# A change to a kernel

A Trainium2 kernel in raw Bass. Each change is traced through the code before it is run; then its result is given, and at the end why.

## The inputs

From the reference program:

~~~python
kernel_name = 'mk_cond_resid_d4_seqx_r4_f61d52'
~~~

The reference program's inputs, by name, type and shape:

~~~text
x: float32 [8, 256, 512]
cond_2048: float32 [8, 512]
L0_cond_Wq: float32 [256, 256]
L0_cond_Wk: float32 [256, 256]
L0_cond_Wv: float32 [256, 256]
L0_cond_b: float32 [1]
L1_cond_W_emb: float32 [512, 1024]
L1_cond_b_emb: float32 [1024]
L1_cond_g_norm: float32 [512]
L1_cond_W_qkv: float32 [512, 1536]
L1_cond_g_q: float32 [32]
L1_cond_g_k: float32 [32]
L1_cond_W_out: float32 [512, 512]
L2_cond_W_ih: float32 [512, 1536]
L2_cond_W_hh: float32 [512, 1536]
L2_cond_b_ih: float32 [1536]
L2_cond_b_hh: float32 [1536]
L3_cond_rms_weight: float32 [512]
L3_cond_Wk: float32 [512, 512]
L3_cond_Wo: float32 [512, 512]
L3_cond_ln_gamma: float32 [512]
L3_cond_ln_beta: float32 [512]
~~~

## The kernel

This version passes the check below. Parts that the changes do not touch are left out, as marked.

~~~python
from contextlib import ExitStack
import numpy as np
import concourse.bass as bass
from concourse import mybir
F32 = mybir.dt.float32
F16 = mybir.dt.float16
ALU = mybir.AluOpType
ACT = mybir.ActivationFunctionType
AX = mybir.AxisListType
P = 128
B, N, D = 8, 256, 512
H = 16
DH0 = N // H
DH1 = D // H
NC, DC = N // P, D // P
G = H // 4
MC = 3 * DC
NB = 8
TB = N // NB
EPS = 1e-6
QS = 32.0
LOGIT0 = 1.0 / (QS * QS * DH0 ** 0.5)
LOGIT1 = 1.0 / (QS * QS * DH1 ** 0.5)
ROW = 4096.0
MASKED = 60000.0
HS = 2.0 ** 11
WS = 2.0 ** 10
GS = HS * WS
IS = 2.0 ** 6
def build(nc, x, cond, Wq0, Wk0, Wv0, b0, W_emb, b_emb, g_norm, W_qkv, g_q, g_k, W_out,
          W_ih, W_hh, b_ih, b_hh, rms_w, Wk3, Wo3, gamma, beta, out):
    top = ExitStack()
    with top:
        def sem(name):
            return top.enter_context(nc.semaphore(name))
        def sb(ctx, name, shape, dt=F32):
            return ctx.enter_context(nc.sbuf_tensor(name, shape, dt))
        def scratch(name, shape, dt):
            return nc.dram_tensor(name, shape, dt, kind="Internal").ap()
# ... lines 40 to 42 left out
        pA, pB, pC, pD = [top.enter_context(nc.psum_tensor(f"bank_pair_{n}", [P, 2, 512], F32)) for n in "ABCD"]
        xT = sb(top, "xT", [P, DC, B, N])
# ... lines 45 to 60 left out
def as_f32(rep):
    return rep[:, :, :, :].rearrange("p n h d -> p (n h d)").bitcast(F32)
def key_weights(rep):
    start = DC * 3 * D
    return as_f32(rep)[:, start:start + DC * D].rearrange("p (c n) -> p c n", c=DC)
def attention(nc, sem, sb, x, cond, Wq0, Wk0, Wv0, b0, W_emb, b_emb, g_norm, W_qkv, g_q, g_k, W_out,
              mask_rows, parts0, parts1, pA, pB, pC, pD, xT, ident, condT, rep, W_ih, w_ih):
    w_in, w_ih_ld, w_ih_hi, w_ih_lo = w_ih
    with ExitStack() as ctx:
        def t(name, shape, dt=F32):
            return sb(ctx, name, shape, dt)
# ... lines 72 to 114 left out
        tick = t("tick", [P, 1])
# ... lines 116 to 130 left out
        with ExitStack() as prep:
# ... lines 132 to 136 left out
            def _(sp):
                for n, w in enumerate((Wq0, Wk0, Wv0)):
                    sp.dma_start(w0[n], w.rearrange("(c p) n -> p c n", p=P)).then_inc(c_w0, 16)
                sp.dma_start(cond_sb, cond).then_inc(c_cond, 16)
                sp.dma_start(xs[:, :, :], x[bass.ds(0, 1), :, :].rearrange("o (c p) d -> p (o c) d", p=P)).then_inc(ld_x, 16)
                we = W_emb.rearrange("(c p) n -> p c n", p=P)
                for n in range(2):
                    sp.dma_start(wemb[n], we[:, 2 * n:2 * n + 2, :]).then_inc(c_emb, 16)
                sp.wait_ge(c_rows, 2)
                sp.dma_start(mask_rows, rows[:, :, :]).then_inc(c_rows_out, 16)
            @block.scalar
            def _(act):
                nc.scalar.preload_act_table_set("natural_log_exp_and_others")
            @block.gpsimd
            def _(pool):
                pool.wait_ge(c_zero, 2)
                pool.affine_select(out=ident[:, :], in_=ident[:, :], compare_op=ALU.not_equal, fill=1.0,
                                   base=0, pattern=[[-1, P]], channel_multiplier=1).then_inc(c_diag, 1)
                pool.affine_select(out=low_sel[:, :], in_=low_sel[:, :], compare_op=ALU.not_equal, fill=1.0,
                                   base=-66, pattern=[[0, 1]], channel_multiplier=1).then_inc(c_diag, 1)
                for row in (65, 66):
                    pool.dma_start(bcol[row:row + 1, :], b0.rearrange("(a n) -> a n", a=1)).then_inc(c_bias, 16)
                pool.wait_ge(c_diag, 2)
                nc.gpsimd.memset(k_rep[:, :, :].bitcast(F32), 0.0).then_inc(c_fill, 1)
            @block.vector
            def _(dve):
# ... lines 163 to 177 left out
                for n in range(3):
                    src = (pA, pA, pB)[n][:, n % 2, :].rearrange("p (c o) -> p c o", c=NC)
                    nc.vector.tensor_copy(W0T[:, n, :, :], src).then_inc(c_copied, 1)
                dve.wait_ge(c_condt, 1)
                nc.vector.tensor_copy(condT[:, :, :], pC[:, 0, 0:DC * B].rearrange("p (c b) -> p c b", c=DC)).then_inc(c_copied, 1)
# ... lines 183 to 253 left out
        BESIDE = list(beside())
# ... lines 255 to 259 left out
        def _(sp):
            def load_x(b, first=False):
                if not first:
                    sp.wait_ge(v_ps, b)
                    sp.dma_start(xs[:, :, :], x[bass.ds(b, 1), :, :].rearrange("o (c p) d -> p (o c) d", p=P)).then_inc(ld_x, 16)
                    sp.wait_ge(kf_ok, b)
                sp.dma_start(mask_bc[:, :], cond[bass.ds(b, 1), :].broadcast_to([P, D])).then_inc(ld_mask, 16)
            def load_x1(b, first=False):
                if not first:
                    sp.wait_ge(res_ps, b)
                sp.dma_start(x1[:, :, :], x[bass.ds(b, 1), :, :].rearrange("o (c p) d -> p (o c) d", p=P)).then_inc(ld_x1, 16)
            def spread(b, first=False):
                if not first:
                    sp.wait_ge(st_ps, b * U0)
                sp.dma_start(k_rep[64:67, :, :], mask_rows[bass.ds(b, 1), :, :].rearrange("o r t -> (o r) t").unsqueeze(1)
                             .broadcast_to([3, H, D])).then_inc(ld_rows, 16)
                for i, (rep0, rows) in enumerate(((q_rep, ((0, 0), (0, 32), (1, 16), (1, 48))), (k_rep, ((2, 0), (2, 16), (3, 32), (3, 48))))):
                    for n, ready in ((0, q_hi_ok), (1, q_lo_ok)) if i == 0 else ((2, k_hi_ok), (3, k_lo_ok)):
                        sp.wait_ge(ready, b + 1)
                        sp.dma_start(parts0[n].rearrange("(c h) d t -> (h d) c t", c=2), part[n][:, :, :]).then_inc(st_parts, 16)
                    sp.wait_ge(st_parts, b * 64 + (i + 1) * 32)
                    for n, row in rows:
                        sp.dma_start(rep0[row:row + DH0, :, :], parts0[n].rearrange("h d t -> d h t")).then_inc(ld_rep, 16)
            def place_max(b):
                sp.wait_ge(max_ok, b + 1)
                sp.dma_start(q_rep[96:97, :, :].rearrange("o h (c t) -> o (h c) t", c=DC), max_row[:, :]).then_inc(ld_max, 16)
            def move_y(b):
                for g in range(G):
                    sp.wait_ge(y_ok, b * G + g + 1)
                    for j in range(4):
                        r = (4 * g + j) * DH0
                        sp.dma_start(y[r % P:r % P + DH0, r // P, :], y_pad[g % 2][32 * j:32 * j + DH0, :]).then_inc(ld_y[g % 2], 16)
            def spread1(e):
                Q, K = ((0, 0), (0, 64), (1, 32), (1, 96)), ((2, 0), (2, 32), (3, 64), (3, 96))
# ... lines 294 to 341 left out
            def project_v(half):
                for tc in range(2 * half, 2 * half + 2):
                    for c in range(NC):
                        last = nc.tensor.matmul(pC[:, tc // 2, (tc % 2) * N:(tc % 2) * N + N], xs[:, c, tc * P:tc * P + P],
                                                W0T[:, 2, c, :], start=(tc % 2 == 0 and c == 0), stop=(c == NC - 1),
                                                skip_group_check=True)
                if half == 1:
                    last.then_inc(v_ps, 1)
# ... lines 350 to 363 left out
            def max_to_row(b):
                pe.wait_ge(neg_max, b + 1)
                nc.tensor.matmul(pA[0:H * DC, 0, 0:P], head_max[:, :], ident[:, :], start=True, stop=True).then_inc(max_ps, 1)
# ... lines 367 to 372 left out
                def unit(u):
                    return u // 2 // DC, u // 2 % DC, slice(u % 2 * N, u % 2 * N + N)
                def weigh(u):
                    g, kc, queries = unit(u)
                    pe.wait_ge(exp_ok, b * U0 + (u + 1))
                    if u % (2 * DC) == 0 and g >= 2:
                        pe.wait_ge(y_ok, b * G + (g - 1))
                    for j in range(4):
                        last = nc.tensor.matmul(pC[32 * j:32 * j + 32, g % 2, queries], v_aug[:, kc, 4 * g + j, :],
                                                probs[u // 2 % 2][:, j, queries],
                                                start=(u % (2 * DC) == 0), stop=(kc == DC - 1), skip_group_check=True)
                    last.then_inc(pv_ps, 1)
# ... lines 385 to 426 left out
            def v_tokens(e, n):
                tc, c = n // DC, n % DC
                if n == 0:
                    pe.wait_ge(hln_ok, e * M8 + M8)
                if c == 0 and tc == 1:
                    pe.wait_ge(qn_ok, e * M8 + M8)
                last = nc.tensor.matmul(pD[:, tc, :], xnT[:, c, tc * P:tc * P + P], wqkv[:, c, 2 * D:3 * D],
                                        start=(c == 0), stop=(c == DC - 1))
                if n == NC * DC - 1:
                    last.then_inc(v1_ps, 1)
# ... lines 437 to 452 left out
            def max1_to_row(e):
                pe.wait_ge(neg_max1, e + 1)
                nc.tensor.matmul(pC[0:H * NC, 0, 0:P], head_max1[:, :], ident[:, :], start=True, stop=True).then_inc(max1_ps, 1)
# ... lines 456 to 481 left out
            def residual(e, oc):
                if oc == 0:
                    pe.wait_ge(oT_ok, e * G + G)
                o = pD[:, oc // 2, (oc % 2) * N:(oc % 2) * N + N]
                for tc in range(NC):
                    nc.tensor.matmul(o[:, tc * P:tc * P + P], x1[:, tc, oc * P:oc * P + P], ident[:, :],
                                     start=(oc % 2 == 0 and tc == 0), stop=False, skip_group_check=True)
                for c in range(DC):
                    last = nc.tensor.matmul(o, wout[:, c, oc * P:oc * P + P], oT[:, c, :], start=False, stop=(c == DC - 1),
                                            skip_group_check=True)
                if oc == DC - 1:
                    last.then_inc(res_ps, 1)
# ... lines 494 to 511 left out
            def film_chunk(m):
                for k in range(DC):
                    last = nc.tensor.matmul(pD[:, 0, m * B:m * B + B], wemb[k // 2][:, k % 2, m * P:m * P + P], condT[:, k, :],
                                            start=(m == 0 and k == 0), stop=(k == DC - 1), skip_group_check=True)
                last.then_inc(c_film, 1)
# ... lines 517 to 536 left out
        def _(act):
            def q_parts(b):
                act.wait_ge(q_ps, b + 1)
                nc.scalar.activation(q_hi[:, :, :], pA[:, :, :], ACT.Copy, scale=QS).then_inc(q_hi_ok, 1)
            def kv_parts(b):
                act.wait_ge(kf_ok, b + 1)
                nc.scalar.activation(k_hi[:, :, :], kf[:, :, :], ACT.Copy).then_inc(k_hi_ok, 1)
                act.wait_ge(v_ps, b + 1)
                nc.scalar.activation(v_aug[:, :, :, 0:DH0], pC[:, :, :].rearrange("p a (b h d) -> p (a b) h d", b=2, d=DH0),
                                     ACT.Copy).then_inc(v_ok, 1)
            def max_rows(b):
                act.wait_ge(max_ps, b + 1)
                nc.scalar.activation(max_row[:, :], pA[0:H * DC, 0, 0:P], ACT.Copy).then_inc(max_ok, 1)
            def attend(b):
                for u in range(U0):
                    act.wait_ge(st_ps, b * U0 + (u + 1))
                    if u >= 4:
                        act.wait_ge(pv_ps, b * U0 + (u - 3))
                    nc.scalar.activation(probs[u // 2 % 2][:, :, u % 2 * N:u % 2 * N + N],
                                         pair[u % 2][:, :, :].rearrange("p a (b t) -> p (a b) t", b=2), ACT.Exp, scale=LOGIT0).then_inc(exp_ok, 1)
                act.wait_ge(sums_ok, b * G + G)
                nc.scalar.activation(sums[:, :], sums[:, :], ACT.Ln).then_inc(log0_ok, 1)
                act.wait_ge(log0_ok, b + 1)
                nc.scalar.activation(sums[:, :], sums[:, :], ACT.Exp, scale=-1.0).then_inc(inv_ok, 1)
            def token_rms(e):
                for c in range(NC):
                    if c < NC - 1:
                        act.wait_ge(x1_ok, e * (NC - 1) + (c + 1))
                    else:
                        act.wait_ge(x1_last, e + 1)
                    nc.scalar.activation(xn[:, c, :], x1[:, c, :], ACT.Square, accum_out=sq_sum[:, c:c + 1]).then_inc(ss_ok, 1)
                act.wait_ge(ss_ok, e * 2 + 2)
                nc.scalar.activation(rstd[:, :], sq_sum[:, :], ACT.Ln, bias=eps_d[:, 0:1]).then_inc(sse_ok, 1)
                act.wait_ge(sse_ok, e + 1)
                nc.scalar.activation(rstd[:, :], rstd[:, :], ACT.Exp, scale=-0.5).then_inc(rstd_ok, 1)
            def qk_chunk(e, m):
                def head_rms(m):
                    act.wait_ge(hss_ps, e * M8 + (m + 1))
                    if m >= 2:
                        act.wait_ge(qn_ok, e * M8 + (m - 1))
                    nc.scalar.activation(head_rstd[m % 2][:, :], pD[:, 0, 0:N], ACT.Ln, bias=eps_h[:, 0:1]).then_inc(hln_ok, 1)
                    act.wait_ge(hln_ok, e * M8 + (m + 1))
                    nc.scalar.activation(head_rstd[m % 2][:, :], head_rstd[m % 2][:, :], ACT.Exp, scale=-0.5).then_inc(hrs_ok, 1)
                def hi_part(m):
                    if m == 0 and not isinstance(e, int):
                        act.wait_ge(st_parts, e * 64 + 128)
                    act.wait_ge(qn_ok, e * M8 + (m + 1))
                    nc.scalar.activation(hi1[:, m // DC, m % DC, :], qn[m % 2][:, :], ACT.Copy).then_inc(hi_ok, 1)
                if m < M8:
                    act.wait_ge(qk_ps, e * M8 + (m + 1))
# ... lines 587 to 595 left out
            def inverse1(e, g):
                act.wait_ge(pv1_ps, e * G + (g + 1))
                if g >= 1:
                    act.wait_ge(oT_ok, e * G + g)
                nc.scalar.activation(inv_sum[:, :], pD[:, g % 2, N:2 * N], ACT.Ln).then_inc(log1_ok, 1)
                act.wait_ge(log1_ok, e * G + (g + 1))
                nc.scalar.activation(inv_sum[:, :], inv_sum[:, :], ACT.Exp, scale=-1.0).then_inc(inv1_ok, 1)
            def steps(order, e, b):
                for kind, n in order:
# ... lines 605 to 608 left out
                    elif kind == "v" and n == NC * DC - 1:
                        act.wait_ge(v1_ps, e + 1)
                        nc.scalar.activation(v1[:, :, :], pD[:, :, :], ACT.Copy).then_inc(v1_ok, 1)
                    elif kind == "row1":
                        act.wait_ge(max1_ps, e + 1)
                        nc.scalar.activation(max1_row[:, :], pC[0:H * NC, 0, 0:P], ACT.Copy).then_inc(max1_ok, 1)
                    elif kind == "score1":
                        act.wait_ge(st1_ps, e * H + (n + 1))
# ... lines 617 to 637 left out
            for k in range(DC):
                nc.scalar.activation(w_in[:, 0, k, :], w_ih_f32[:, k, :], ACT.Copy, scale=WS).then_inc(w_ih_hi, 1)
            steps(ALONE1[ROW1:], B - 1, None)
        @block.vector
        def _(dve):
            def q_parts(b, first=False):
                dve.wait_ge(q_hi_ok, b + 1)
                nc.vector.scalar_tensor_tensor(out=q_lo[:, :, :], in0=pA[:, :, :], scalar=QS, in1=q_hi[:, :, :],
                                               op0=ALU.mult, op1=ALU.subtract).then_inc(q_lo_ok, 1)
                if not first:
                    add_last(b - 1)
                dve.wait_ge(ld_mask, b * 16 + 16)
                dve.wait_ge(k_ps, b + 1)
                for c in range(NC):
                    last = nc.vector.scalar_tensor_tensor(out=kf[:, c, :], in0=pB[:, c, :], scalar=QS, in1=mask_bc[:, :],
                                                          op0=ALU.mult, op1=ALU.mult)
                last.then_inc(kf_ok, 1)
            def k_part(b):
                dve.wait_ge(kf_ok, b + 1)
                dve.wait_ge(k_hi_ok, b + 1)
                nc.vector.tensor_tensor(k_lo[:, :, :], kf[:, :, :], k_hi[:, :, :], ALU.subtract).then_inc(k_lo_ok, 1)
            def attend(b):
                for g in range(G):
                    dve.wait_ge(pv_ps, b * U0 + 2 * DC * (g + 1))
                    if g >= 1:
                        dve.wait_ge(y_ok, b * G + g)
                    nc.vector.memset(tick[:, :], 0.0).then_inc(ticked, 1)
                    nc.vector.stream_shuffle(sums[:, :], pC[:, g % 2, :], [16 + n % 16 for n in range(32)]).then_inc(sums_ok, 1)
                    if g < G - 1:
# ... lines 667 to 672 left out
            def add_last(e):
                for n in range(2):
                    dve.wait_ge(ld_y[n], e * 128 + 128)
                dve.wait_ge(ld_x1, e * 16 + 16)
                nc.vector.tensor_tensor(x1[:, NC - 1, :], x1[:, NC - 1, :], y[:, NC - 1, :], ALU.add).then_inc(x1_last, 1)
            def normalise(e):
                dve.wait_ge(rstd_ok, e + 1)
                for c in range(NC):
                    nc.vector.tensor_scalar(xn[:, c, :], x1[:, c, :], rstd[:, c:c + 1], D ** 0.5, ALU.mult, ALU.mult).then_inc(xn_ok, 1)
            def tokens(e):
                dve.wait_ge(xnT_ps, e + 1)
                for c in range(DC):
                    nc.vector.tensor_scalar(xnT[:, c, :], pD[:, c // 2, (c % 2) * N:(c % 2) * N + N],
                                            film_scale[:, c, bass.ds(e, 1)], film_shift[:, c, bass.ds(e, 1)],
                                            ALU.mult, ALU.add).then_inc(xnT_ok, 1)
            def qk_chunk(e, m):
                def lo_part(m):
                    dve.wait_ge(hi_ok, e * M8 + (m + 1))
                    nc.vector.tensor_tensor(lo1[:, m // DC, m % DC, :], qn[m % 2][:, :], hi1[:, m // DC, m % DC, :],
                                            ALU.subtract).then_inc(lo_ok, 1)
                dve.wait_ge(hrs_ok, e * M8 + (m + 1))
                if m >= 2:
# ... lines 695 to 722 left out
            def residual(e):
                dve.wait_ge(res_ps, e + 1)
                dve.wait_ge(oT_ok, e * G + G)
                nc.vector.tensor_tensor(xT[:, :, bass.ds(e, 1), :].rearrange("p c o t -> p c (o t)"),
                                        pD[:, :, :].rearrange("p a (b t) -> p (a b) t", b=2), oT[:, :, :], ALU.add).then_inc(xT_ok, 1)
# ... lines 728 to 731 left out
            dve.wait_ge(c_b, 2)
            nc.vector.tensor_tensor(brow[64:67, :], bcol[64:67, :], brow[64:67, :], ALU.subtract).then_inc(c_b, 1)
            dve.wait_ge(c_b, 3)
            nc.vector.tensor_scalar(q_rep[64:67, :, :], q_rep[64:67, :, :], brow[64:67, 0:1], None, ALU.add).then_inc(c_b, 1)
# ... lines 736 to 763 left out
            for k in range(DC):
                dve.wait_ge(w_ih_hi, k + 1)
                nc.vector.scalar_tensor_tensor(out=w_in[:, 1, k, :], in0=w_ih_f32[:, k, :], scalar=WS, in1=w_in[:, 0, k, :],
                                               op0=ALU.mult, op1=ALU.subtract).then_inc(w_ih_lo, 1)
            steps(ALONE1[ROW1 + 1:], B - 1, None)
            residual(B - 1)
        @block.gpsimd
        def _(pool):
            pair_of_rows = float(np.array([ROW, ROW], np.float16).view(np.float32)[0])
            nc.gpsimd.memset(v_aug[:, :, :, DH0:], 1.0).then_inc(c_later, 1)
            for tile, v in ((bemb_c, b_emb), (gn_c, g_norm)):
                pool.dma_start(tile[:, :], v.rearrange("(c p) -> p c", p=P), allow_slow_non_contiguous=True).then_inc(c_vec, 16)
            pool.wait_ge(c_later, 1)
            nc.gpsimd.memset(k_rep[96:97, :, :].bitcast(F32), pair_of_rows).then_inc(c_later, 1)
            pool.wait_ge(c_later, 2)
            nc.gpsimd.memset(max1_rows[:, :, :].bitcast(F32), 0.0).then_inc(c_later, 1)
            for j in range(4):
                for tile, v in ((gq, g_q), (gk, g_k)):
                    pool.dma_start(tile[32 * j:32 * j + 32, :], v.rearrange("(p a) -> p a", a=1)).then_inc(c_vec, 16)
            with pool.Fori(0, B) as b:
                pool.wait_ge(ld_x1, b * 16 + 16)
                for c in range(NC - 1):
                    for n in range(2):
                        pool.wait_ge(ld_y[n], b * 128 + 64 * (c + 1))
                    nc.gpsimd.tensor_tensor(x1[:, c, :], x1[:, c, :], y[:, c, :], ALU.add).then_inc(x1_ok, 1)
def recurrence(nc, sem, sb, W_ih, W_hh, b_ih, b_hh, Wk3, Wo3, pA, pB, pC, pD, xT, ident, condT, rep, w_ih, woT, block_sums,
               norm, norm_from):
    with ExitStack() as ctx:
        def t(name, shape, dt=F32):
            return sb(ctx, name, shape, dt)
# ... lines 794 to 798 left out
        gi_n = t("gi_n", [P, N + 1 + TB, DC, B])
        X_PART = DC * B * TB
        x_part = gi_n[:, :, :, :].rearrange("p t c b -> p (t c b)")[:, (TB + 1) * DC * B:].bitcast(F16)
        def x_rows(blk, part, first, chunks):
            return x_part[:, bass.ds(blk * (2 * X_PART) + (part * X_PART + first * B * TB), chunks * B * TB)]
        bias_in = t("bias_in", [P, MC])
# ... lines 805 to 819 left out
        tick = t("tick2", [P, 1])
# ... lines 821 to 826 left out
        x_hi, x_lo, later_hi, later_lo, gi_ps, gi_out, begun, seeded, zeros = (
            sem("gru_" + n) for n in ("x_hi", "x_lo", "later_hi", "later_lo", "gi_ps", "gi_out", "begun", "seeded", "zeros"))
# ... lines 829 to 831 left out
        n_in, h_un, x_add, ticked = (sem("gru_" + n) for n in ("n_in", "h_un", "x_add", "ticked"))
        block = ctx.enter_context(nc.Block())
        CHUNKS = (range(0, 1), range(1, DC))
        SLICE = (slice(0, 1), slice(1, DC))
# ... lines 836 to 839 left out
        BLOCKS = N // TB
        BODY = 2
        TURN = 8
        ROWS = MC * TURN // TB
        TERMS = 4 * DC
        SHARE = ROWS * TERMS // TURN
        RZ = 2 * DC
        W_HH_FROM = 3
        def halves(ps):
            return ps.rearrange("p (c s b) -> p c b s", s=2, b=B)
        def blocks(eng, step, product):
            with eng.Fori(0, BLOCKS - 1) as blk:
                with eng.Fori(0, TB // TURN) as q:
                    for j in range(TURN):
                        step(blk * TB + q * TURN + j, j % 2, blk)
                        product(blk + 1, q, j)
            with eng.Fori(0, TB // BODY) as k:
                for j in range(BODY):
                    step(k * BODY + (N - TB + j), j, BLOCKS - 1)
        def row_chunk(q, i):
            return q + RZ if i == ROWS - 1 else q * (ROWS - 1) + i
        def ended(j):
            return [i for i in range(ROWS) if j * SHARE < (i + 1) * TERMS <= (j + 1) * SHARE]
        @block.sync
        def _(sp):
            sp.dma_start(bih_c[:, :], b_ih.rearrange("(c p) -> p c", p=P), allow_slow_non_contiguous=True).then_inc(b_ld, 16)
            sp.dma_start(bhh_c[:, :], b_hh.rearrange("(c p) -> p c", p=P), allow_slow_non_contiguous=True).then_inc(b_ld, 16)
            sp.dma_start(staged, W_hh.rearrange("(c p) n -> p c n", p=P)).then_inc(w_ld, 16)
            for tile, w in ((wk, Wk3), (wo, Wo3)):
                sp.dma_start(tile, w.rearrange("(c p) n -> p c n", p=P)).then_inc(wko_ld, 16)
            *columns, gamma_bc, norm_ld = norm
            cond, rms_w, beta, gamma = norm_from
            for tile, row in zip(columns, (cond[1:2, :].rearrange("a n -> (a n)"), rms_w, beta)):
                sp.dma_start(tile[:, :], row.rearrange("(c p) -> p c", p=P), allow_slow_non_contiguous=True).then_inc(norm_ld, 16)
            sp.dma_start(gamma_bc[:, :], gamma.rearrange("(a n) -> a n", a=1).broadcast_to([P, D])).then_inc(norm_ld, 16)
        @block.tensor
        def _(pe):
            def input_product(blk, m, n, bank):
                k, w, part = n // 4, n // 2 % 2, n % 2
                return nc.tensor.matmul(bank, w_in[w][:, k, bass.ts(m, P)], x_rows(blk, part, k, 1), start=(n == 0), stop=(n == TERMS - 1))
            def step(step, j, blk):
                pe.wait_ge(seeded, step * 6 + 5)
                def gate(ps, first, part, ks):
                    for c in CHUNKS[part]:
                        o = (c - CHUNKS[part][0]) * 2 * B
                        for k in ks:
                            for w in w_part:
                                last = nc.tensor.matmul(ps[part][:, o:o + 2 * B], w[:, k, (first + c) * P:(first + c) * P + P],
                                                        moving[:, k, :, :].rearrange("p s b -> p (s b)"), start=False,
                                                        stop=(k == DC - 1), skip_group_check=True)
                    return last
                pe.wait_ge(lo_done, step * 2 + 1)
                for ps, first in ((pR, 0), (pN, 2 * DC), (pZ, DC)):
                    for part in range(2):
                        if ps is pZ and part == 1:
                            pe.wait_ge(seeded, step * 6 + 6)
                        gate(ps, first, part, CHUNKS[0])
                pe.wait_ge(lo_done, step * 2 + 2)
                for part in range(2):
                    for ps, first, done in ((pR, 0, r_ps), (pN, 2 * DC, n_ps), (pZ, DC, z_ps)):
                        gate(ps, first, part, CHUNKS[1]).then_inc(done, 1)
            def product(blk, q, j):
                if j == 0:
                    pe.wait_ge(later_lo, blk)
                for at in range(j * SHARE, (j + 1) * SHARE):
                    i, n = at // TERMS, at % TERMS
                    if n == 0 and i == 0:
                        pe.wait_ge(gi_out, blk * MC + q * ROWS)
                    if n == 0 and i >= 2:
                        pe.wait_ge(gi_out, blk * MC + q * ROWS + (i - 1))
                    last = input_product(blk, row_chunk(q, i), n, pG[i % 2])
                    if n == TERMS - 1:
                        last.then_inc(gi_ps, 1)
            def first_products(m):
                if m >= 2:
                    pe.wait_ge(gi_out, m - 1)
                for n in range(TERMS):
                    if m == 0 and n % 4 == 0:
                        pe.wait_ge(x_lo, n // 4 + 1)
                    last = input_product(0, m, n, pG[m % 2])
                last.then_inc(gi_ps, 1)
            def transpose(n):
                w, bank = ((wk, pA), (wk, pB), (wo, pC), (wo, pA))[n]
                if n == 3:
                    pe.wait_ge(wT_ok, 1)
                for hf in range(2):
                    kc = 2 * (n % 2) + hf
                    for hc in range(DC):
                        last = nc.tensor.transpose(bank[:, hf, hc * P:hc * P + P], w[:, kc, hc * P:hc * P + P], ident[:, :])
                last.then_inc(wT_ps, 1)
# ... lines 930 to 946 left out
        def _(act):
            for k in range(DC):
                nc.scalar.activation(x_rows(0, 0, k, 1).rearrange("p (b t) -> p b t", b=B), xT[:, k, :, 0:TB], ACT.Copy).then_inc(x_hi, 1)
            nc.scalar.preload_act_table_set("sigmoid_and_others")
            def seed(step, kind, part):
                c0, c1 = SLICE[part].start, SLICE[part].stop
                if kind == "n":
                    ps, src = pN, bias_hn[:, c0:c1, :]
                else:
                    first = DC if kind == "z" else 0
                    ps, src = pZ if kind == "z" else pR, gi_rz[:, bass.ds(step, 1), first + c0:first + c1, :].rearrange("p o c b -> p (o c) b")
                nc.scalar.activation(ps[part].rearrange("p (c s b) -> p c s b", s=2, b=B),
                                     src.unsqueeze(2).broadcast_to([P, c1 - c0, 2, B]), ACT.Copy).then_inc(seeded, 1)
            def step(step, j, blk):
                def gate(kind, part):
                    src, dst, ready, done, func = {
                        "r": (r_pre, r_gate, r_sum, r_ok, ACT.Sigmoid), "z": (z_pre, z_gate, z_sum, z_ok, ACT.Sigmoid),
                        "n": (n_pre, cand, n_sum, n_ok, ACT.Tanh)}[kind]
                    act.wait_ge(ready, step * 2 + (part + 1))
                    nc.scalar.activation(dst[:, SLICE[part], :], src[:, SLICE[part], :], func, scale=1.0 / GS).then_inc(done, 1)
                gate("r", 0)
                gate("z", 0)
                seed(step + 1, "r", 0)
                gate("r", 1)
                gate("n", 0)
                seed(step + 1, "z", 0)
                seed(step + 1, "r", 1)
                seed(step + 1, "n", 0)
                act.wait_ge(n_mul, step * 2 + 2)
                seed(step + 1, "n", 1)
                gate("z", 1)
                gate("n", 1)
                seed(step + 1, "z", 1)
            def evacuate(blk, count, m, bank, is_n):
                act.wait_ge(gi_ps, blk * MC + count)
                src = bank.rearrange("p (b t) -> p b t", b=B)
                if is_n:
                    dst, scale = gi_n[:, bass.ts(blk, TB), bass.ds(m - RZ, 1), :], GS / WS
                else:
                    dst, scale = gi_rz[:, bass.ts(blk, TB), bass.ds(m, 1), :], GS / 2 / WS
                nc.scalar.activation(dst.rearrange("p t o b -> p b (t o)"), src, ACT.Identity, bias=bias_in[:, bass.ds(m, 1)],
                                     scale=scale).then_inc(gi_out, 1)
            def product(blk, q, j):
                for i in ended(j):
                    evacuate(blk, q * ROWS + (i + 1), row_chunk(q, i), pG[i % 2], i == ROWS - 1)
                if j == TURN - 2:
                    act.wait_ge(gi_out, blk * MC + q * ROWS + (ROWS - 1))
            act.wait_ge(b_ok, 4)
            for m in range(MC):
                if W_HH_FROM <= m < W_HH_FROM + DC:
                    k = m - W_HH_FROM
                    if k == 0:
                        act.wait_ge(w_ld, 16)
                    nc.scalar.activation(w_part[0][:, k, :], staged[:, k, :], ACT.Copy, scale=WS).then_inc(w_hi, 1)
                evacuate(0, m + 1, m, pG[m % 2], m >= RZ)
            act.wait_ge(begun, 1)
            act.wait_ge(gi_out, MC)
            act.wait_ge(zeros, 1)
            for kind in "rnz":
                for part in range(2):
                    seed(0, kind, part)
            blocks(act, step, product)
        @block.vector
        def _(dve):
            for k in range(DC):
                dve.wait_ge(x_hi, k + 1)
                nc.vector.tensor_tensor(x_rows(0, 1, k, 1).rearrange("p (b t) -> p b t", b=B), xT[:, k, :, 0:TB], x_rows(0, 0, k, 1).rearrange('p (b t) -> p b t', b=B), ALU.subtract).then_inc(x_lo, 1)
            dve.wait_ge(b_ld, 32)
            nc.vector.tensor_tensor(bias_in[:, 0:RZ], bih_c[:, 0:RZ], bhh_c[:, 0:RZ], ALU.add).then_inc(b_ok, 1)
            nc.vector.tensor_scalar(bias_in[:, RZ:], bih_c[:, RZ:], GS, None, ALU.mult).then_inc(b_ok, 1)
            nc.vector.tensor_scalar(bias_hn[:, :, :], bhh_c[:, RZ:].unsqueeze(2).broadcast_to([P, DC, B]), GS / 2, None, ALU.mult).then_inc(b_ok, 1)
            dve.wait_ge(b_ok, 3)
            nc.vector.tensor_scalar(bias_in[:, 0:RZ], bias_in[:, 0:RZ], GS / 2, None, ALU.mult).then_inc(b_ok, 1)
            nc.vector.tensor_scalar(state[1][:, :, :], condT[:, :, :], HS, None, ALU.mult).then_inc(h_ok, 1)
            for part in range(2):
                nc.vector.tensor_scalar(moving[:, SLICE[part], 0, :], condT[:, SLICE[part], :], HS, None, ALU.mult).then_inc(hi_done, 1)
            dve.wait_ge(h_ok, 1)
            for part in range(2):
                dve.wait_ge(hi_done, part + 1)
                nc.vector.tensor_tensor(moving[:, SLICE[part], 1, :], state[1][:, SLICE[part], :], moving[:, SLICE[part], 0, :],
                                        ALU.subtract).then_inc(lo_done, 1)
            for k in range(DC):
                dve.wait_ge(w_hi, k + 1)
                nc.vector.scalar_tensor_tensor(out=w_part[1][:, k, :], in0=staged[:, k, :], scalar=WS, in1=w_part[0][:, k, :],
                                               op0=ALU.mult, op1=ALU.subtract).then_inc(w_lo, 1)
            for n, (w, bank) in enumerate(((wkT, pA), (wkT, pB), (woT, pC), (woT, pA))):
                dve.wait_ge(wT_ps, n + 1)
                kc = 2 * (n % 2)
                nc.vector.tensor_copy(w[:, :, kc * P:kc * P + 2 * P].rearrange("p h (f k) -> p f h k", f=2),
                                      bank[:, :, :].rearrange("p f (h k) -> p f h k", h=DC)).then_inc(wT_ok, 1)
            def step(step, j, blk):
                old, new = state[1 - j % 2], state[j % 2]
                def sum_r(part):
                    dve.wait_ge(r_ps, step * 2 + (part + 1))
                    nc.vector.tensor_reduce(r_pre[:, SLICE[part], :], halves(pR[part]), AX.X, ALU.add).then_inc(r_sum, 1)
                def sum_z(part):
                    dve.wait_ge(z_ps, step * 2 + (part + 1))
                    nc.vector.tensor_reduce(z_pre[:, SLICE[part], :], halves(pZ[part]), AX.X, ALU.add).then_inc(z_sum, 1)
                def mul_n(part):
                    dve.wait_ge(n_ps, step * 2 + (part + 1))
                    dve.wait_ge(r_ok, step * 2 + (part + 1))
                    nc.vector.tensor_tensor(n_terms[:, SLICE[part], 0:2, :], pN[part].rearrange("p (c s b) -> p c s b", s=2, b=B),
                                            r_gate[:, SLICE[part], :].unsqueeze(2).broadcast_to([P, len(CHUNKS[part]), 2, B]),
                                            ALU.mult).then_inc(n_mul, 1)
                def sum_n(part):
                    if part == 0:
                        dve.wait_ge(n_in, step + 1)
                    dve.wait_ge(n_mul, step * 2 + (part + 1))
                    nc.vector.tensor_reduce(n_pre[:, SLICE[part], :], n_terms[:, SLICE[part], :, :].rearrange("p c s b -> p c b s"), AX.X,
                                            ALU.add).then_inc(n_sum, 1)
                def kept(part):
                    dve.wait_ge(z_ok, step * 2 + (part + 1))
                    nc.vector.tensor_tensor(z_old[:, SLICE[part], :], z_gate[:, SLICE[part], :], old[:, SLICE[part], :], ALU.mult).then_inc(zh_ok, 1)
                def taken(part):
                    dve.wait_ge(n_ok, step * 2 + (part + 1))
                    nc.vector.scalar_tensor_tensor(out=z_new[:, SLICE[part], :], in0=z_gate[:, SLICE[part], :], scalar=1.0,
                                                   in1=cand[:, SLICE[part], :], op0=ALU.subtract, op1=ALU.mult).then_inc(zn_ok, 1)
                def new_state(part):
                    dve.wait_ge(zn_ok, step * 2 + (part + 1))
                    for out, done in ((moving[:, SLICE[part], 0, :], hi_done), (new[:, SLICE[part], :], st_ok)):
                        nc.vector.scalar_tensor_tensor(out=out, in0=z_new[:, SLICE[part], :], scalar=-HS, in1=z_old[:, SLICE[part], :],
                                                       op0=ALU.mult, op1=ALU.add).then_inc(done, 1)
                def lo_part(part):
                    dve.wait_ge(st_ok, step * 2 + (part + 1))
                    nc.vector.tensor_tensor(moving[:, SLICE[part], 1, :], new[:, SLICE[part], :], moving[:, SLICE[part], 0, :],
                                            ALU.subtract).then_inc(lo_done, 1)
                sum_r(0)
                dve.wait_ge(x_add, step + 1)
                sum_z(0)
                mul_n(0)
                sum_r(1)
                sum_n(0)
                kept(0)
                mul_n(1)
                taken(0)
                sum_z(1)
                sum_n(1)
                new_state(0)
                lo_part(0)
                kept(1)
                taken(1)
                new_state(1)
                lo_part(1)
            def nothing(*_):
                pass
            blocks(dve, step, nothing)
        @block.gpsimd
        def _(pool):
            def input_n(step):
                nc.gpsimd.tensor_copy(n_terms[:, :, 2, :], gi_n[:, bass.ds(step, 1), :, :].rearrange("p o c b -> p (o c) b")).then_inc(n_in, 1)
            def step(step, j, blk):
                pool.wait_ge(lo_done, step * 2 + 4)
                input_n(step + 1)
                pool.wait_ge(x_add, step + 2)
                nc.gpsimd.tensor_tensor(unscaled[:, :, :], state[j % 2][:, :, :], unit[:, :, :], ALU.mult).then_inc(h_un, 1)
                pool.wait_ge(h_un, step + 1)
                xt = xT[:, :, :, bass.ds(step, 1)].rearrange("p c b o -> p c (b o)")
                nc.gpsimd.tensor_tensor(xt, xt, unscaled[:, :, :], ALU.add).then_inc(x_add, 1)
                pool.wait_ge(x_add, step + 3)
                pool.wait_ge(summed, step + 1)
                nc.gpsimd.tensor_tensor(tick[:, :], unit[:, 0, 0:1], unit[:, 0, 0:1], ALU.mult).then_inc(ticked, 1)
                total = block_sums[:, :, :, bass.ds(blk, 1)].rearrange("p c b o -> p c (b o)")
                nc.gpsimd.tensor_tensor(total, total, xt, ALU.add).then_inc(summed, 1)
            def product(blk, q, j):
                if j == TURN - 2:
                    pool.wait_ge(gi_out, blk * MC + q * ROWS + ROWS)
            nc.gpsimd.memset(block_sums[:, :, :, :], 0.0).then_inc(summed, 1)
            nc.gpsimd.memset(unit[:, :, :], 1.0 / HS).then_inc(x_add, 1)
            nc.gpsimd.memset(gi_n[:, N:N + 1, :, :], 0.0).then_inc(x_add, 1)
            nc.gpsimd.memset(gi_rz[:, N:, :, :], 0.0).then_inc(zeros, 1)
            with pool.Fori(1, BLOCKS) as blk:
                src = xT[:, :, :, bass.ts(blk, TB)]
                hi, lo = (x_rows(blk, n, 0, DC).rearrange("p (c b t) -> p c b t", c=DC, b=B) for n in range(2))
                nc.gpsimd.tensor_copy(hi, src).then_inc(later_hi, 1)
                pool.wait_ge(later_hi, blk)
                nc.gpsimd.tensor_tensor(lo, src, hi, ALU.subtract).then_inc(later_lo, 1)
            pool.wait_ge(later_lo, BLOCKS - 1)
            pool.wait_ge(gi_out, MC)
            input_n(0)
            blocks(pool, step, product)
def block_attention(nc, sem, sb, out, pA, pB, pC, pD, xT, ident, wkT, woT, block_sums, norm, w_in):
    R = B * NB
    query_c, rms_c, beta_c, gamma_bc, norm_ld = norm
    with ExitStack() as ctx:
        def t(name, shape, dt=F32):
            return sb(ctx, name, shape, dt)
        query = t("query", [P, DC])
        ones = t("ones", [P, P])
        eps_d = t("eps_d3", [P, 1])
        eps_1 = t("eps_1", [P, 1])
        tick = t("tick3", [P, 2 * NC])
        key_sq = t("key_sq", [P, DC, 2, R])
        key_rstd = t("key_rstd", [P, R])
        score = t("score", [P, B, NB])
        smax = t("smax", [P, B])
        sden = t("sden", [P, B])
        block_proj = t("block_proj", [P, DC, R])
        weighted = t("weighted", [P, DC, B, NB])
        projT = t("projT", [P, DC, B])
        xp = t("xp", [P, DC, B, N])
        xb = t("xb", [P, DC, B, N])
        stats = [t(f"stats{n}", [P, NC, 6]) for n in range(2)]
        mv = [t(f"mv{n}", [P, NC, 2]) for n in range(2)]
        ln_rstd = [t(f"ln_rstd{n}", [P, NC]) for n in range(2)]
        ln_shift = [t(f"ln_shift{n}", [P, NC]) for n in range(2)]
        places = w_in[:, :, :, :].rearrange("p s c n -> p (s c n)").bitcast(F32)
        places = [places[:, n * NC * D:(n + 1) * NC * D].rearrange("p (c d) -> p c d", c=NC) for n in range(4)]
        ln, ln_g = places[0:2], places[2:4]
        res = t("res", [P, B, NC, D])
        ones_ok, qw_ok, key_ps, sq_ok, dot_ok, sum_ps, rs_ok, sm, bp_ps, bp_ok, wt_ok, pj_ok, xb_act, xb_dve, xp_dve, xp_act, xp_pool = (
            sem("blk_" + n) for n in ("ones", "qw", "key_ps", "sq", "dot", "sum_ps", "rs", "sm", "bp_ps", "bp", "wt", "pj",
                                      "xb_act", "xb_dve", "xp_dve", "xp_act", "xp_pool"))
        y_ps, xb_ps, st_ok, mv_ok, log_ok, rstd_ok, shift_ok, ln_ok, g_ok, res_ok, stored, ticked = (
            sem("norm_" + n) for n in ("y_ps", "xb_ps", "st", "mv", "log", "rstd", "shift", "ln", "g", "res", "stored", "ticked"))
        block = ctx.enter_context(nc.Block())
        banks = ((pA, pB), (pC, pD))
        XP = ((range(0, 2), xp_dve), (range(2, 5), xp_act), (range(5, B), xp_pool))
        XB_ACT = DC // 2
        LAST = B // 2 - 1
        @block.sync
        def _(sp):
            with sp.Fori(0, B) as b:
                for tc in range(NC):
                    sp.wait_ge(res_ok, b * NC + (tc + 1))
                    sp.dma_start(out[bass.ds(b, 1), tc * P:tc * P + P, :].rearrange("o p d -> p (o d)"),
                                 res[:, bass.ds(b, 1), tc, :].rearrange("p o d -> p (o d)")).then_inc(stored, 16)
            sp.wait_ge(stored, 16 * B * NC)
        @block.tensor
        def _(pe):
# ... lines 1176 to 1182 left out
            def project_sums(kc):
                for c in range(DC):
                    last = nc.tensor.matmul(pC[:, 0, kc * R:kc * R + R], woT[:, c, kc * P:kc * P + P], sumsT[c],
                                            start=(kc == 0 and c == 0), stop=(c == DC - 1), skip_group_check=True)
                return last
# ... lines 1188 to 1197 left out
            last.then_inc(bp_ps, 1)
            def tile_of(src, bank, b, tc):
                for c in range(DC):
                    last = nc.tensor.transpose(bank[:, tc, c * P:c * P + P], src[:, c, b, tc * P:tc * P + P], ident[:, :])
                return last
            def projected(b):
                for elements, done in XP:
                    if b in elements:
                        pe.wait_ge(done, (b + 1 - elements[0]) * DC)
            pe.wait_ge(xb_act, XB_ACT)
            pe.wait_ge(xb_dve, DC - XB_ACT)
            def with_beta(b):
                for tc in range(NC):
                    if b >= 2:
                        pe.wait_ge(res_ok, b * NC + tc - 3)
                    tile_of(xb, banks[b % 2][1], b, tc).then_inc(xb_ps, 1)
# ... lines 1214 to 1217 left out
            def with_projection(b):
                projected(b)
                for tc in range(NC):
                    if b >= 2:
                        pe.wait_ge(ln_ok, b * NC + tc - 3)
                    tile_of(xp, banks[b % 2][0], b, tc).then_inc(y_ps, 1)
# ... lines 1224 to 1229 left out
        def _(act):
# ... lines 1231 to 1235 left out
            for c in range(XB_ACT):
                if c == 1:
# ... lines 1238 to 1241 left out
                    act.wait_ge(bp_ps, 1)
                    nc.scalar.activation(block_proj[:, :, :], pC[:, 0, 0:DC * R].rearrange("p (c r) -> p c r", c=DC), ACT.Copy).then_inc(bp_ok, 1)
                    act.wait_ge(sm, 3)
                    nc.scalar.activation(score[:, :, :], score[:, :, :], ACT.Exp).then_inc(sm, 1)
                nc.scalar.activation(xb[:, c, :, :], xT[:, c, :, :], ACT.Identity, bias=beta_c[:, c:c + 1]).then_inc(xb_act, 1)
            act.wait_ge(pj_ok, 1)
            for b in XP[1][0]:
                for c in range(DC):
                    nc.scalar.activation(xp[:, c, b, :], xT[:, c, b, :], ACT.Identity, bias=projT[:, c, b:b + 1]).then_inc(xp_act, 1)
            with act.Fori(0, B // 2) as i:
                for n in range(2):
# ... lines 1253 to 1261 left out
        def _(dve):
# ... lines 1263 to 1272 left out
            for c in range(XB_ACT, DC):
                if c == DC - 1:
# ... lines 1275 to 1279 left out
                    dve.wait_ge(sm, 2)
                    nc.vector.tensor_tensor(score[:, :, :], score[:, :, :], smax[:, :].unsqueeze(2).broadcast_to([P, B, NB]), ALU.subtract).then_inc(sm, 1)
                nc.vector.tensor_scalar(xb[:, c, :, :], xT[:, c, :, :], beta_c[:, c:c + 1], None, ALU.add).then_inc(xb_dve, 1)
            dve.wait_ge(sm, 4)
            nc.vector.tensor_reduce(sden[:, :], score[:, :, :], AX.X, ALU.add).then_inc(sm, 1)
# ... lines 1285 to 1295 left out
            for b in XP[0][0]:
                for c in range(DC):
                    nc.vector.tensor_scalar(xp[:, c, b, :], xT[:, c, b, :], projT[:, c, b:b + 1], None, ALU.add).then_inc(xp_dve, 1)
            def statistics(i, n):
                for tc in range(NC):
                    dve.wait_ge(y_ps, i * 2 * NC + (n * NC + tc + 1))
                    nc.vector.bn_stats(stats[n][:, tc, :], banks[n][0][:, tc, :]).then_inc(st_ok, 1)
                for tc in range(NC):
                    dve.wait_ge(st_ok, i * 2 * NC + (n * NC + tc + 1))
                    nc.vector.memset(tick[:, n * NC + tc:n * NC + tc + 1], 0.0).then_inc(ticked, 1)
                    nc.vector.bn_aggr(mv[n][:, tc, :], stats[n][:, tc, :]).then_inc(mv_ok, 1)
            def shift(i, n):
                dve.wait_ge(rstd_ok, i * 2 + (n + 1))
                nc.vector.scalar_tensor_tensor(out=ln_shift[n][:, :], in0=mv[n][:, :, 0:1].rearrange("p c o -> p (c o)"), scalar=-1.0,
                                               in1=ln_rstd[n][:, :], op0=ALU.mult, op1=ALU.mult).then_inc(shift_ok, 1)
            def result(i, n):
                for tc in range(NC):
                    if tc == 0:
                        dve.wait_ge(xb_ps, i * 2 * NC + (n * NC + NC))
                    dve.wait_ge(g_ok, i * 2 * NC + (n * NC + tc + 1))
                    nc.vector.tensor_tensor(res[:, bass.ds(i * 2 + n, 1), tc, :].rearrange("p o d -> p (o d)"), banks[n][1][:, tc, :],
                                            ln_g[n][:, tc, :], ALU.add).then_inc(res_ok, 1)
# ... lines 1318 to 1327 left out
        @block.gpsimd
        def _(pool):
            pool.wait_ge(pj_ok, 1)
            for b in XP[2][0]:
                for c in range(DC):
                    nc.gpsimd.tensor_tensor(xp[:, c, b, :], xT[:, c, b, :], projT[:, c, b:b + 1].broadcast_to([P, N]), ALU.add).then_inc(xp_pool, 1)
            with pool.Fori(0, B // 2) as i:
                for n in range(2):
                    for tc in range(NC):
                        pool.wait_ge(ln_ok, i * 2 * NC + (n * NC + tc + 1))
                        nc.gpsimd.tensor_tensor(ln_g[n][:, tc, :], ln[n][:, tc, :], gamma_bc[:, :], ALU.mult).then_inc(g_ok, 1)
_INS = ['x', 'cond_2048', 'L0_cond_Wq', 'L0_cond_Wk', 'L0_cond_Wv', 'L0_cond_b', 'L1_cond_W_emb', 'L1_cond_b_emb', 'L1_cond_g_norm',
        'L1_cond_W_qkv', 'L1_cond_g_q', 'L1_cond_g_k', 'L1_cond_W_out', 'L2_cond_W_ih', 'L2_cond_W_hh', 'L2_cond_b_ih', 'L2_cond_b_hh',
        'L3_cond_rms_weight', 'L3_cond_Wk', 'L3_cond_Wo', 'L3_cond_ln_gamma', 'L3_cond_ln_beta']
def kernel(**inputs):
# ... lines 1343 to 1348 left out
    for name in _INS:
        a = _np.ascontiguousarray(inputs[name])
        arrays[f"in_{name}_dram"] = a
        args.append(nc.dram_tensor(f"in_{name}_dram", a.shape, _mybir.dt.from_np(a.dtype), kind="ExternalInput").ap())
    args.append(nc.dram_tensor("out_0_dram", (B, N, D), F32, kind="ExternalOutput").ap())
# ... lines 1354 to 1357 left out
~~~

## The check

Each version is built for the chip and then run in the instruction-level simulator with its race detector on. The run must end, and the outputs must be finite and agree with the reference within bounds. A version can fail by a data race, a semaphore race, a deadlock, NaN or inf, wrong values, a read of memory that it has not written, or a refusal by the build. The simulator fills memory that was never written with NaN and refuses most reads of bytes that still belong to an earlier tile.

## Change 1, to the kernel above

~~~diff
--- before.py
+++ after.py
@@ -998,6 +998,9 @@
                     if k == 0:
                         act.wait_ge(w_ld, 16)
                     nc.scalar.activation(w_part[0][:, k, :], staged[:, k, :], ACT.Copy, scale=WS).then_inc(w_hi, 1)
+                if m + 1 < BLOCKS:
+                    nc.scalar.activation(x_rows(m + 1, 0, 0, DC).rearrange("p (c b t) -> p c b t", c=DC, b=B), xT[:, :, :, bass.ts(m + 1, TB)],
+                                         ACT.Copy).then_inc(later_hi, 1)
                 evacuate(0, m + 1, m, pG[m % 2], m >= RZ)
             act.wait_ge(begun, 1)
             act.wait_ge(gi_out, MC)
@@ -1025,15 +1028,24 @@
                 dve.wait_ge(hi_done, part + 1)
                 nc.vector.tensor_tensor(moving[:, SLICE[part], 1, :], state[1][:, SLICE[part], :], moving[:, SLICE[part], 0, :],
                                         ALU.subtract).then_inc(lo_done, 1)
+            def split(blk):
+                dve.wait_ge(later_hi, blk)
+                hi, lo = (x_rows(blk, n, 0, DC).rearrange("p (c b t) -> p c b t", c=DC, b=B) for n in range(2))
+                nc.vector.tensor_tensor(lo, xT[:, :, :, bass.ts(blk, TB)], hi, ALU.subtract).then_inc(later_lo, 1)
+            for blk in range(1, 4):
+                split(blk)
             for k in range(DC):
                 dve.wait_ge(w_hi, k + 1)
                 nc.vector.scalar_tensor_tensor(out=w_part[1][:, k, :], in0=staged[:, k, :], scalar=WS, in1=w_part[0][:, k, :],
                                                op0=ALU.mult, op1=ALU.subtract).then_inc(w_lo, 1)
+            split(4)
             for n, (w, bank) in enumerate(((wkT, pA), (wkT, pB), (woT, pC), (woT, pA))):
                 dve.wait_ge(wT_ps, n + 1)
                 kc = 2 * (n % 2)
                 nc.vector.tensor_copy(w[:, :, kc * P:kc * P + 2 * P].rearrange("p h (f k) -> p f h k", f=2),
                                       bank[:, :, :].rearrange("p f (h k) -> p f h k", h=DC)).then_inc(wT_ok, 1)
+                if n + 5 < BLOCKS:
+                    split(n + 5)
             def step(step, j, blk):
                 old, new = state[1 - j % 2], state[j % 2]
                 def sum_r(part):
@@ -1114,12 +1126,6 @@
             nc.gpsimd.memset(unit[:, :, :], 1.0 / HS).then_inc(x_add, 1)
             nc.gpsimd.memset(gi_n[:, N:N + 1, :, :], 0.0).then_inc(x_add, 1)
             nc.gpsimd.memset(gi_rz[:, N:, :, :], 0.0).then_inc(zeros, 1)
-            with pool.Fori(1, BLOCKS) as blk:
-                src = xT[:, :, :, bass.ts(blk, TB)]
-                hi, lo = (x_rows(blk, n, 0, DC).rearrange("p (c b t) -> p c b t", c=DC, b=B) for n in range(2))
-                nc.gpsimd.tensor_copy(hi, src).then_inc(later_hi, 1)
-                pool.wait_ge(later_hi, blk)
-                nc.gpsimd.tensor_tensor(lo, src, hi, ALU.subtract).then_inc(later_lo, 1)
             pool.wait_ge(later_lo, BLOCKS - 1)
             pool.wait_ge(gi_out, MC)
             input_n(0)
~~~

### Trace

1. The diff, in order.
- ACT, inside `for m in range(MC)`: for m = 0..6 a Copy from `xT[:, :, :, bass.ts(m + 1, TB)]` into the fp16 high half of block m+1 in `x_part`, with `later_hi` +1.
- DVE: a new `split(blk)` waits `later_hi`, writes the low half of block blk, and increments `later_lo`. Calls are blocks 1, 2, 3 before the `w_lo` loop, 4 after it, and 5, 6, 7 after transposed-weight copies n = 0, 1, 2.
- Pool: the `Fori(1, BLOCKS)` loop that did both writes and both increments is removed. Its four leading memsets stay, as does `pool.wait_ge(later_lo, BLOCKS - 1)`.

2. Counts. BLOCKS = 256 / 32 = 8 and MC = 12. `if m + 1 < BLOCKS` holds for m = 0..6, so `later_hi` reaches 7. First trip: m = 0 writes block 1. Middle: m = 3 writes block 4. Last: m = 6 writes block 7. On DVE, `if n + 5 < BLOCKS` holds for n = 0, 1, 2, giving blocks 5, 6, 7. `later_lo` therefore reaches 7, as Pool's wait asks. PE's `pe.wait_ge(later_lo, blk)` asks for 1..7. Each semaphore now has one incrementing engine, and the increments come in block order, so a given count names one block.

3. Can the new waits form a cycle? `split(1..3)` need ACT trips m = 0..2. The copy at m = 2 stands behind `evacuate(0, 2, 1, ...)`, which needs `gi_ps` 2. PE's first two products need `x_lo` 1..4, which DVE issued at the head of its block. ACT also needs `b_ok` 4, issued by DVE before the splits. The four `w_hi` increments come in m = 3..6, and the copy for block 4 follows the first of them. When DVE passes `w_hi` 4, ACT is in m = 6, with only the copy for block 7 left and no wait before it. Transpose n = 3 waits `wT_ok` 1, incremented before `split(5)`. No printed line closes a cycle. PE lines 930 to 946 are left out, so its exact order of products and transposes is not seen.

4. Are the operands legal? The ACT source and destination are `[P, 4, 8, 32]`, fp32 to fp16 in SBUF, with Copy as the function. The DVE operands have the same shape, and all their start partitions are 0. `x_rows(blk, part, 0, DC)` spans 4 * 8 * 32 = 1024 fp16 values, which matches. No PSUM is touched.

5. Does a reader meet an unfinished half? DVE waits `later_hi >= blk` before reading `hi`, and PE waits `later_lo >= blk`, which follows both halves. Pool's later in-place writes to `xT` come after `pool.wait_ge(later_lo, BLOCKS - 1)`, so after the DVE reads and, through `later_hi`, after the ACT reads. That wait closes both hazards on `xT`.

6. Next come the bytes beneath `x_part`, which is a view of `gi_n`. One `gi_n` time row is DC * B = 32 floats, and the tile has 289 rows, 9248 floats. `x_part` begins at float (TB + 1) * 32 = 1056. One x block has 2048 fp16 values = 1024 floats, so block b covers floats 1056 + 1024b up to 2080 + 1024b. Its high half takes the first 512 floats and its low half the last 512.
- Block 1: 2080..3104.
- Block 6: 7200..8224, with the low half at 7712..8224.
- Block 7: 8224..9248, ending exactly at the tile's end.

7. Do ACT's evacuations in the same loop strike these bytes? `evacuate(0, ...)` with `is_n` writes `gi_n[:, 0:32]`, floats 0..1024, below 1056. In a later turn, block 1's evacuation writes 1024..2048, which touches x block 0 only. Block 0's products had finished by `act.wait_ge(gi_out, MC)`, since each evacuation waits on its `gi_ps`. Block 1's own x data at 2080 is clear.

8. The remaining writer of `gi_n` is Pool: `nc.gpsimd.memset(gi_n[:, N:N + 1, :, :], 0.0).then_inc(x_add, 1)`. N = 256, so it writes floats 256 * 32 = 8192 up to 8224. By step 6 that is the last 32 floats (64 fp16 values) of block 6's low half, the tail of chunk k = 3. Does anything order it with `split(6)`?
Before the change, the low half of block 6 was written by Pool, later in the same queue than the memset and after Pool's own waits on `later_hi`. After the change the writer is DVE.

9. Looking for an order from the memset to DVE's write. The memset increments `x_add`. DVE first waits on `x_add` in `step`: `dve.wait_ge(x_add, step + 1)`, well after the splits; at step 0 it even asks only for 1, which the `unit` memset supplies. Before `split(6)` DVE waits on `b_ld`, `b_ok`, `h_ok`, `hi_done`, `x_hi`, `w_hi`, `wT_ps` 1 and 2, and `later_hi` up to 6. These come from Sync, DVE itself, ACT and PE.
ACT's waits up to m = 5 are `b_ok`, `w_ld` and `gi_ps`; its `zeros` wait, the one on a Pool memset, stands after the whole m loop. PE's printed waits before the transposes are `x_lo`, `gi_out` and `wT_ok`. None begins in Pool's memsets.

10. Looking for the opposite order. Pool's memsets have no wait in front of them in this block, so nothing puts them after `split(6)`. The Trainium skill's overview of the architecture says engines run their own streams in parallel and synchronize only through semaphores, so being early in Pool's queue orders nothing on DVE. A late memset would zero 64 low-part values that PE reads for block 6. The two writes are an unordered write-write pair.
PE's unseen lines 930 to 946 could hold a wait on a Pool semaphore before the second transpose, but no printed line shows a purpose for one.

11. The other memsets: `block_sums` and `unit` do not overlap `x_part`. `gi_rz[:, N:]` is a different buffer by name; its declaration is left out. ACT's high half of block 6 ends at float 7712 and block 7 starts at 8224, so neither meets the zeroed row. The collision is confined to floats 8192..8224.

12. Weighing. Counts, waits and shapes hold, and no cycle appears. The fault is one overlap: Pool's zeroing of `gi_n` row 256 and DVE's `split(6)` write into the same 128 bytes per partition, once ordered by Pool's own waits on `later_hi` and now unordered. It exists on every schedule as a missing order, whereas wrong values would need the memset to land unusually late. The forecast is that the race detector reports this pair; the reservation is the unseen PE tail.

Verdict before the run: it fails with a data race (chance of passing: 8 in 100).

### Result

The version failed with a data race.

~~~text
RaceCondition: Single-core race (core 0)
WRITE(gi_n) without proper synchronization with prior op WRITE(gi_n) which is Pool instruction #42, but this WRITE is only synchronized with Pool instructions through #39.
Prior Instruction I-6214 :  PL Memset out=[dt.float32@gi_n_set+8192:[[9248, 128], [1, 32]]] mode=Const constant=0  update:S[gru_x_add]++1
Current Instruction I-5712 : DVE TensorTensor wait:S[gru_later_hi]>=6 out=[dt.float16@gi_n_set+15424:[[18496, 128], [1, 1024]]] in=[dt.float32@xT_set+192:[[8192, 128], [256, 32], [1, 32]], dt.float16@gi_n_set+14400:[[18496, 128], [1, 1024]]] op=AluOpType.subtract  update:S[gru_later_lo]++1
~~~

## Trying a fix

Steps 8 to 10 found this: the memset at +8192 is Pool's I-6214, and DVE's I-5712 is `split(6)`, fp16 +15424 being float 7712. DVE knows Pool only through #39. This repair orders #42 first; its own count, `x_add` 2, does so and no earlier wait supplies it.

~~~diff
--- before.py
+++ after.py
@@ -1033,4 +1033,5 @@
                 hi, lo = (x_rows(blk, n, 0, DC).rearrange("p (c b t) -> p c b t", c=DC, b=B) for n in range(2))
                 nc.vector.tensor_tensor(lo, xT[:, :, :, bass.ts(blk, TB)], hi, ALU.subtract).then_inc(later_lo, 1)
+            dve.wait_ge(x_add, 2)
             for blk in range(1, 4):
                 split(blk)
~~~

Count 2 needs both the `unit` and the `gi_n` memsets, so all DVE splits follow the zeroing. Pool has no wait before those memsets, so no cycle can form. The third `x_add` increment comes only in Pool's `step`, after `later_lo` 7, hence after this wait. The low half of block 6 still overwrites row 256 as the old Pool loop did. What remains is a second fault behind the first, perhaps in left-out PE lines. Chance of passing: 90 in 100.

The patched version passed the check.

The run confirms that the wait removes the race and that no second fault or deadlock shows in the simulator; the patched version was not run on a chip. It cures the fault with more order than needed: only `split(6)` meets the zeroed row. Standing before `split(1)`, the wait also holds back blocks 1 to 5, the `w_lo` writes and two transposed-weight copies until the memsets of `unit` and of row 256 have completed.

## Why change 1 failed

The rule is from the Trainium skill's architecture page: engines are ordered only through semaphores. In the passing kernel both writes stood in Pool's stream, the memset first, and between them stood Pool's own wait on `later_hi`, which Pool's copies after the memset incremented, so the memset was complete before the later write. Moving the second write to DVE took that protection away.

A chip has the same missing order: a late memset would zero low-part values that PE multiplies. How likely that timing is was not measured.

The trace in hindsight. The forecast was right. Steps 6 and 8 decided it by placing the zeroed row inside block 6's low half, and step 9 then found no path from the memset to DVE. Steps 3 and 10 left PE's unprinted tail open; the message settles the ordering doubt. The patched version, with the same splits, ran to its end, which settles the cycle doubt in the simulator.

To carry over. When a write moves to another engine and its buffer is a view laid over a larger tile, convert every remaining read and write of that tile to the same unit and look for a semaphore path between the moved write and each overlapping access on another engine, including initial memsets that the old engine's own waits used to order.
